# A change to a kernel

A Trainium2 kernel in Tile. Each change is traced through the code before it is run; then its result is given, and at the end why.

## The reference

~~~python
import numpy as np
import jax
import jax.numpy as jnp
def _softmax(x, axis=-1):
    return jax.nn.softmax(x, axis=axis)
def _gelu(x):
    return jax.nn.gelu(x, approximate=True)
def _silu(x):
    return jax.nn.silu(x)
def _sigmoid(x):
    return jax.nn.sigmoid(x)
def _layernorm(x, axis=-1, eps=1e-5):
    m = jnp.mean(x, axis=axis, keepdims=True)
    v = jnp.var(x, axis=axis, keepdims=True)
    return (x - m) / jnp.sqrt(v + eps)
def _scatter_add(tgt, idx, src, axis=0):
    return tgt.at[idx].add(src)
def _segment_sum(src, seg, n):
    return jax.ops.segment_sum(src, seg, n)
kernel_name = 'mk_gnn_preln_d1_gnn_64_194223'
def setup_inputs(seed: int = 0):
    np.random.seed(seed)
    _w = jnp.asarray
    def _rec_inputs():
        import jax
        import jax.numpy as jnp
        _gk = jax.random.key(seed)
        x = -0.000202 + 1 * jax.random.normal(jax.random.fold_in(_gk, 1), (100000, 64), jnp.float32)
        _s = jax.random.randint(jax.random.fold_in(_gk, 2), (1600000,), 0, 100000, jnp.int32)
        _d = jax.random.randint(jax.random.fold_in(_gk, 3), (1600000,), 0, 100000, jnp.int32)
        _loop = jnp.arange(100000, dtype=jnp.int32)
        src = jnp.concatenate([_s, _d, _loop])
        dst = jnp.concatenate([_d, _s, _loop])
        _o = jnp.argsort(dst, stable=True)
        src = src[_o]
        dst = dst[_o]
        return x, src, dst
    x, src, dst = _rec_inputs()
    def _L0_gnn_setup():
        import jax, jax.numpy as jnp
        import numpy as np
        V = 100000
        E = 1600000
        C_IN = 64
        C_OUT = 64
        key = jax.random.key(seed)
        k1, k2, k3, k4, k5 = jax.random.split(key, 5)
        features = jax.random.normal(k1, (V, C_IN), dtype=jnp.float32)
        src = jax.random.randint(k2, (E,), 0, V, dtype=jnp.int32)
        tgt = jnp.sort(jax.random.randint(k3, (E,), 0, V, dtype=jnp.int32))
        W = jax.random.normal(k4, (C_OUT, 2 * C_IN), dtype=jnp.float32) * (1.0 / np.sqrt(2 * C_IN))
        b = jax.random.normal(k5, (C_OUT,), dtype=jnp.float32) * 0.01
        return {'features': features, 'src': src, 'tgt': tgt, 'W': W, 'b': b}
    _L0_gnn_all = _L0_gnn_setup()
    _L0_gnn_in = {k: v for k, v in _L0_gnn_all.items() if k in ('W', 'b', )}
    del _L0_gnn_all
    return {
        "x": x,
        "src": src,
        "dst": dst,
        "L0_gnn_W": _L0_gnn_in["W"],
        "L0_gnn_b": _L0_gnn_in["b"],
    }
def reference(x, src, dst, L0_gnn_W, L0_gnn_b):
    import jax
    import jax.numpy as jnp
    def _L0_gnn_ref(features, src, tgt, W, b):
        import jax, jax.numpy as jnp
        import numpy as np
        V = 100000
        E = 1600000
        C_IN = 64
        C_OUT = 64
        num_v = features.shape[0]
        local = features[tgt]
        nbr = features[src]
        x = jnp.concatenate([local, nbr - local], axis=-1)
        y = jnp.einsum('ec,oc->eo', x, W) + b
        s = jax.ops.segment_sum(y, tgt, num_segments=num_v)
        cnt = jax.ops.segment_sum(jnp.ones((y.shape[0],), y.dtype), tgt, num_segments=num_v)
        cnt = cnt[:, None]
        return jnp.where(cnt > 0, s / jnp.maximum(cnt, 1.0), 0.0)
    h = jnp.maximum(_layernorm(x, axis=-1), 0.0)
    x = x + _L0_gnn_ref(h, src, dst, L0_gnn_W, L0_gnn_b)
    return x
~~~

## The kernel

This version passes the check below. Parts that the changes do not touch are left out, as marked.

~~~python
from contextlib import ExitStack, nullcontext
import numpy as np
import concourse.bacc as bacc
import concourse.bass as bass
import concourse.tile as tile
from concourse import mybir
from concourse._compat import with_exitstack
from concourse.bass import ds
from concourse.bass_utils import run_bass_kernel_spmd
from concourse.masks import make_identity
F32 = mybir.dt.float32
BF16 = mybir.dt.bfloat16
I32 = mybir.dt.int32
I16 = mybir.dt.int16
AF = mybir.ActivationFunctionType
ALU = mybir.AluOpType
AX = mybir.AxisListType
PSUM = bass.MemoryType.PSUM
DRAM = bass.MemoryType.DRAM
POOL = mybir.EngineType.Pool
SP = mybir.EngineType.SP
DVE = mybir.EngineType.DVE
P = 128
EPS = 1e-5
# ... lines 25 to 31 stand in the diff
LAG = 3
GATHER = 1230
STEP = 1300
GAP = 8
# ... lines 36 to 45 stand in the diff
SPILL = 128
PAD = 128
D = 4
NX = NT
BIAS = 0x30000000
END = 0x3A000000
H = 384
PIECE = 1536
COUNTS = 2
GAIN = 2.0 ** 40
PART = 1024
TG = 3
SUB = 8
def f32_of(bits):
    return float(np.array([bits], np.uint32).view(np.float32)[0])
def rows_of(v):
    return -(-(v + 2 * P) // (P * SUB)) * P * SUB
def nodes_per_step(npt):
    return max(t for t in range(4, 29, 4) if npt % t == 0)
def plan(v, e):
    wl = 1 << int(np.log2(82 * v / CH * 1.05))
    ew = wl - PAD
    turns = max(1, min((P // 2 - U0) // SB,
                       round((e - FIRST * CHUNK - 2 * U0 * ew) / (2 * SB * ew + KB * CHUNK))))
# ... lines 70 to 76 stand in the diff
    R, C = x.shape
    C1 = C + 1
    C3 = 3 * C
    CE = C3 + 1
    CT = C3 + 2
    NPT = R // P
    T = nodes_per_step(NPT)
    NW, EW = src_w.shape
    WL = EW + PAD
    SETS = NW // 2
    NCB = -(-V // CS)
    NHB = 2 * NCB
    CSH = CS // 2
    NS = NCB + NX
# ... lines 91 to 103 stand in the diff
    hb = dram.tile([R, C], F32, name="hb")
    h3 = dram.tile([RT, CT], BF16, name="h3")
    acc = dram.tile([R, C1], F32, name="acc")
    base_f = dram.tile([NMT, P], F32, name="base_f")
    base_i = dram.tile([NMT, P], I32, name="base_i")
    wb_d = dram.tile([NW, 1], I32, name="wb_d")
    ksort = dram.tile([NW * WL + NX * P, 1], I32, name="ksort")
    sr_d = dram.tile([SETS, NS, 2, P], I16, name="sr_d")
# ... lines 112 to 118 stand in the diff
    nc.gpsimd.iota(iota, pattern=[[1, P]], base=0, channel_multiplier=0,
                   allow_small_or_imprecise_dtypes=True)
    eps = consts.tile([P, 1], F32, name="eps")
    nc.vector.memset(eps, EPS)
    w_mean = consts.tile([P, 2, C], F32, name="w_mean")
    w_own = consts.tile([P, 2, C], F32, name="w_own")
    nc.vector.memset(w_mean, 0.0)
    nc.vector.memset(w_own, 0.0)
    for i in range(2):
        nc.sync.dma_start(w_own[i * C:i * C + C, i], wT[:C])
        nc.sync.dma_start(w_mean[i * C:i * C + C, i], wT[C:])
    nc.vector.tensor_sub(w_own, w_own, w_mean)
    base_b = consts.tile([P, NMT * P], F32, name="base_b")
    base_r = consts.tile([1, NMT * P], I32, name="base_r")
    pcol = consts.tile([P, 1], F32, name="pcol")
    nc.gpsimd.iota(pcol, pattern=[[0, 1]], base=0, channel_multiplier=1,
                   allow_small_or_imprecise_dtypes=True)
    wb_r = consts.tile([1, NW], I32, name="wb_r")
    turns = consts.tile([1, 2], I32, name="turns")
    ones = consts.tile([P, 1], F32, name="ones")
    nc.vector.memset(ones, 1.0)
    odd = consts.tile([P, 8], F32, name="odd")
    nc.vector.memset(odd, 0.0)
    x_v = x.rearrange("(p t) c -> p t c", p=P)
    hb_v = hb.rearrange("(p t) c -> p t c", p=P)
    h3_v = h3[:R].rearrange("(p t) c -> p t c", p=P)
# ... lines 145 to 162 stand in the diff
        xts = {}
        def load_x(t):
            if t < NPT:
                xts[t] = pre.tile([P, T, C], F32, name="xt", bufs=4)
                nc.sync.dma_start(xts[t], x_v[:, t:t + T])
        load_x(0)
        load_x(T)
        zeros = pre.tile([P, T, C1], F32, name="zeros", bufs=1)
        nc.gpsimd.memset(zeros, 0.0)
        for r in range(R, RT, P):
            n = min(P, RT - r)
            nc.scalar.dma_start(h3[r:r + n], zeros.rearrange("p t c -> p (t c)").bitcast(BF16)[:n, :CT])
        b_sb = pre.tile([P, C], F32, name="b_sb", bufs=1)
        nc.sync.dma_start(b_sb, b.to_broadcast([P, C]))
# ... lines 177 to 179 left out
        for i in range(3):
            nc.vector.tensor_copy(b_part, b_sb)
            nc.vector.tensor_sub(b_sb, b_sb, b_part)
            nc.vector.tensor_copy(b3[32 * i:32 * i + 1], b_part[32 * i:32 * i + 1, None, :].to_broadcast([1, 2, C]))
        ones3 = pre.tile([3 * 32, P], BF16, name="ones3", bufs=1)
        nc.vector.memset(ones3, 1.0)
        least = small.tile([P, NMT], F32, name="least", bufs=1)
        most = small.tile([P, NMT], F32, name="most", bufs=1)
        nc.vector.memset(least, 0.0)
        nc.vector.memset(most, 0.0)
        def bounds(m):
            n = min(P, NCH - m * P)
            d = pre.tile([P, CHUNK], I32, name="d")
            nc.sync.dma_start(d[:n], dst_p[m * P:m * P + n].rearrange("c p j -> c (p j)"))
            nc.vector.tensor_reduce(least[:n, m:m + 1], d[:n], axis=AX.X, op=ALU.min)
            if m == NMT - 1:
                nc.vector.scalar_tensor_tensor(d[:n], d[:n], float(V), d[:n], op0=ALU.is_lt, op1=ALU.mult)
            nc.vector.tensor_reduce(most[:n, m:m + 1], d[:n], axis=AX.X, op=ALU.max)
            if m < NMT - 1:
                return
            span = small.tile([P, NMT], F32, name="span", bufs=1)
            nc.vector.tensor_sub(span, most, least)
            nc.vector.tensor_reduce(odd[:, 0:1], span, axis=AX.X, op=ALU.max)
            nc.vector.tensor_scalar(odd[:, 0:1], odd[:, 0:1], float(P), None, op0=ALU.is_ge)
            l_ps = pre_ps.tile([NMT, P], F32, name="l_ps")
            nc.tensor.transpose(l_ps, least, ident)
            l_f = small.tile([NMT, P], F32, name="l_f", bufs=1)
# ... lines 207 to 213 left out
        for t in range(0, NPT, T):
            load_x(t + 2 * T)
            nc.sync.dma_start(acc_v[:, t:t + T], zeros)
            xt = xts.pop(t)
# ... lines 218 to 227 left out
            parts = pre.tile([P, T, CT], BF16, name="parts", bufs=3)
# ... lines 229 to 254 left out
    with tc.tile_pool(name="rows", bufs=5) as rows, \
            tc.tile_pool(name="index", bufs=2) as index, \
            tc.tile_pool(name="rows_ps", bufs=1, space=PSUM) as rows_ps:
        last = {}
        def number(at, engine, most):
            with tc.issue_after(last[engine].ins):
                return nc.values_load(at, engines=[engine], min_val=0, max_val=most)
        def behind():
            return tc.issue_after(last[DVE].ins) if DVE in last else nullcontext()
        later = []
        count = [0, 0]
        def add_later(due, add):
            later.append((count[0] + due, add))
        def add_now(all_of_them=False):
            while later and (all_of_them or (later[0][0] <= count[0] and count[0] - count[1] >= GAP)):
                later.pop(0)[1]()
                count[1] = count[0]
        def one_hot(out, numbers, n):
            shape = [out.shape[0], out.shape[1], n // D, D]
            nc.vector.tensor_tensor(out.rearrange("p k (a d) -> p k a d", d=D),
                                    numbers[:, :, None].to_broadcast(shape),
                                    upto[:shape[0], :n].rearrange("p (a d) -> p a d", d=D)[:, None].to_broadcast(shape),
                                    ALU.is_equal)
        def chunks(first, n, dynamic=None):
            def load(q):
                k = min(KG, n - q)
                at = slice(first + q, first + q + k) if dynamic is None else ds(dynamic + q, k)
                si = index.tile([P, KG, J], I32, name="si")
                nc.sync.dma_start(si[:, :k], src_p[at].rearrange("k p j -> p k j"))
                di = index.tile([P, KG, J], I32, name="di")
                nc.sync.dma_start(di[:, :k], dst_p[at].rearrange("k p j -> p k j"))
                rel = index.tile([P, KG, J], F32, name="rel", bufs=1)
                nc.vector.tensor_sub(rel[:, :k], di[:, :k], base_b[:, at][:, :, None].to_broadcast([P, k, J]))
# ... lines 288 to 294 stand in the diff
                if dynamic is None:
                    nc.gpsimd.indirect_dma_start(
                        out=acc, out_offset=bass.IndirectOffsetOnAxis(ap=rows_to, axis=0),
                        in_=sums, in_offset=None, compute_op=ALU.add)
                else:
                    at = number(base_r[0:1, ds(dynamic + q, 1)], POOL, V)
                    nc.gpsimd.dma_start(acc[ds(at, P)], sums, accum_op=ALU.add)
            ahead = load(0)
            before = None
            for q in range(n + 1):
                u = q % KG
                if q < n and u == 0:
                    si, near, to = ahead
                if q < n:
                    hot = rows.tile([P, J, P], BF16, name="hot", bufs=3)
                    nb = rows.tile([P, J, CT], BF16, name="nb")
                if before is not None:
                    ps = rows_ps.tile([P, CE], F32, name="ps")
                for j in range(J):
# ... lines 314 to 316 left out
                    if q < n:
                        last[POOL] = nc.gpsimd.indirect_dma_start(
                            out=nb[:, j], out_offset=None, in_=h3,
                            in_offset=bass.IndirectOffsetOnAxis(ap=si[:, u, j:j + 1], axis=0))
                        count[0] += 1
                    if before is not None:
                        nc.tensor.matmul(ps, lhsT=before[1][:, j], rhs=before[2][:, j, :CE], start=j == 0, stop=j == J - 1)
                    if q < n:
                        add_now()
                        yield
                if u == KG - 2 and q + 2 < n:
                    with behind():
                        ahead = load(q + 2)
                if before is not None:
                    sums = rows.tile([P, C1], F32, name="sums", bufs=LAG + 2)
                    with behind():
                        nc.vector.tensor_reduce(sums[:, :C], ps[:, :C3].rearrange("p (s c) -> p c s", s=3),
                                                axis=AX.X, op=ALU.add)
                        nc.vector.tensor_copy(sums[:, C:], ps[:, C3:])
                    add_later((LAG - 1) * J, lambda b=before[0], s=sums: addition(*b, s))
                if q < n:
                    before = ((q, to[:, u:u + 1]), hot, nb)
            add_now(True)
        def drain(events):
            for _ in events:
                pass
        def sort_windows(keys, piece, small, ps):
# ... lines 344 to 376 left out
            def merge(p, k):
# ... lines 378 to 395 left out
                parts = []
# ... lines 397 to 451 left out
            for t in range(len(tail) + 2 * regions):
                for i in range(regions):
                    q = t - 2 * i
                    if 0 <= q < len(tail):
                        if i < len(tail[q]):
# ... lines 457 to 459 left out
                            while due >= 1.0 and nth < NHB and around(nth + 1).stop <= ready:
                                count_next()
                                due -= 1.0
                            yield 2.083 * n + 290
                        if q == len(tail) - 1:
                            ready = min(span * (i + 1), WL)
                            a = span * i
                            if a < WL:
                                nc.sync.dma_start(
                                    ksort[:NW * WL].rearrange("(w l) o -> w (l o)", w=NW)[:, a:ready],
                                    keys[:, a:ready].bitcast(I32))
            assert ready == WL
            end = piece.tile([NX, P], F32, name="end", bufs=1)
            nc.vector.memset(end, f32_of(END))
            nc.sync.dma_start(ksort[NW * WL:].rearrange("(x s) o -> x (s o)", x=NX), end.bitcast(I32))
            lo = piece.tile([NW, NHB + 2], F32, name="lo", bufs=1)
            nc.gpsimd.iota(lo.rearrange("w (c q) -> w c q", q=2), pattern=[[step, NCB + 1], [step // 2, 2]], base=-H,
                           channel_multiplier=0, allow_small_or_imprecise_dtypes=True)
            nc.vector.tensor_scalar(lo, lo, 0.0, float(WL - L), op0=ALU.max, op1=ALU.min)
            here = NHB - (NHB - nth) // 2
            for c in range(here + 1, NHB + 1):
                if nth < here:
                    count_next()
                last[DVE] = nc.vector.tensor_scalar(junk[:, 1], keys[:, around(c)], f32_of(BIAS + (c * CSH << 10)), None, op0=ALU.is_lt,
                                        op1=ALU.add, accum_out=pos[:, c:c + 1])
                yield 1050
            while nth < here:
                count_next()
            nc.vector.tensor_scalar(pos[:, 1:nth + 1], pos[:, 1:nth + 1], 0.5, L / 2, op0=ALU.mult, op1=ALU.add)
            edge = piece.tile([NW, 4, NHB], F32, name="edge", bufs=1)
            mid = pos[:, 1:NHB + 1]
            nc.vector.tensor_scalar(edge[:, 0], mid, float(L), None, op0=ALU.is_ge)
            nc.vector.tensor_scalar(edge[:, 1], mid, 0.0, None, op0=ALU.is_le)
            nc.vector.tensor_scalar(edge[:, 2], lo[:, 1:NHB + 1], 0.0, None, op0=ALU.is_gt)
            nc.vector.tensor_mul(edge[:, 1], edge[:, 1], edge[:, 2])
            nc.vector.tensor_add(mid, mid, lo[:, 1:NHB + 1])
            size = piece.tile([NW, NHB + 1], F32, name="size", bufs=1)
            nc.vector.tensor_sub(size, pos[:, 1:], pos[:, :NHB + 1])
            nc.vector.tensor_scalar(odd[:NW, 2:3], size[:, NHB:], float(NX * P), None, op0=ALU.is_gt)
            nc.vector.tensor_reduce(odd[:NW, 3:5], edge[:, :2], axis=AX.X, op=ALU.max)
            par = small.tile([NW, 2], F32, name="par", bufs=1)
            par_i = piece.tile([NW, 1], I32, name="par_i", bufs=1)
            nc.vector.tensor_copy(par_i, pcol[:NW])
# ... lines 503 to 509 stand in the diff
            for q in range(2):
                nc.vector.scalar_tensor_tensor(at[:, :NCB, q], size[:, :NHB].rearrange("w (c q) -> w c q", q=2)[:, :, 0],
                                               par[:, q:q + 1], pos[:, :NHB].rearrange("w (c q) -> w c q", q=2)[:, :, q],
                                               op0=ALU.mult, op1=ALU.add)
                for i in range(NX):
                    nc.vector.tensor_scalar(at[:, NCB + i, q:q + 1], pos[:, NHB:NHB + 1], float(i * P + q * KS), None,
                                            op0=ALU.add)
# ... lines 517 to 552 stand in the diff
                kf = piece.tile([NW, SL, 2, KS], I32, name="kf", bufs=2)
                for c in range(m):
                    for q in range(2):
                        last[POOL] = nc.gpsimd.indirect_dma_start(
                            out=kf[:, c, q], out_offset=None, in_=ksort,
                            in_offset=bass.IndirectOffsetOnAxis(ap=at_i[:, c0 + c, q:q + 1], axis=0))
                kf = kf.rearrange("w c q s -> w (c q) s")[:, :2 * m]
                sr = piece.tile([NW, 2 * SL, KS], I32, name="sr", bufs=1)[:, :2 * m]
                nc.vector.tensor_scalar(sr, kf, 10, None, op0=ALU.logical_shift_right)
                nc.vector.tensor_tensor(sr, sr, first[:, c0:c0 + m].rearrange("w c q -> w (c q)")[:, :, None]
                                        .to_broadcast([NW, 2 * m, KS]), ALU.subtract)
                s16 = piece.tile([NW, 2 * SL, KS], I16, name="s16", bufs=2)
                nc.vector.tensor_scalar(s16[:, :2 * m], sr, float(2 * CS), -1.0, op0=ALU.min, op1=ALU.max)
                for i in range(2):
                    mine = s16.rearrange("(g i) (c q) s -> i g c q s", i=2, q=2)[i]
                    if mb:
                        for q in range(2):
                            nc.sync.dma_start(sr_d[:, c0:c0 + mb, i ^ q, q * KS:q * KS + KS], mine[:, :mb, q])
                    if mb < m:
                        nc.sync.dma_start(sr_d[:, c0 + mb:c0 + m, i], mine[:, mb:m].rearrange("g c q s -> g c (q s)"))
                nc.vector.tensor_scalar(kf, kf, 1, CH - 1, op0=ALU.logical_shift_right, op1=ALU.bitwise_and)
                df = piece.tile([NW, SL, P], F32, name="df", bufs=1)
                nc.scalar.copy(df.rearrange("w c s -> w (c s)")[:, :m * P], kf.rearrange("w c s -> w (c s)"))
                dt = piece.tile([P, SETS, SL, 2, NH, D], I16, name="dt", bufs=1)
                n4 = 512 // NW
                for c in range(0, m, n4):
                    n = min(n4, m - c)
                    t_ps = g_ps.tile([P, 512], F32, name="gp")
                    t_ps = t_ps[:, :n * NW].rearrange("p (c w) -> p c w", c=n)
                    for i in range(n):
                        nc.tensor.transpose(t_ps[:, i], df[:, c + i], ident[:NW, :NW])
                    for i in range(n):
                        for half in range(NH):
                            nc.scalar.activation(
                                dt[:, :, c + i, :, half],
                                t_ps[:, i].rearrange("p (g i) -> p g i", i=2)[:, :, :, None].to_broadcast([P, SETS, 2, D]),
                                AF.Copy, bias=-float(half * HALF))
                if m == SL:
                    nc.sync.dma_start(dt_d[c0 // SL].rearrange("p g i -> p (g i)"), dt.rearrange("p g c i h d -> p (g c i h d)"))
# ... lines 592 to 623 stand in the diff
            tabs, srs, dts, owns, beyond, ghots, dhots, gs = {}, {}, {}, {}, {}, {}, {}, {}
            def fetch(t):
                u, s = divmod(t, NE)
                if u >= n:
                    return
# ... lines 629 to 650 stand in the diff
                    nc.sync.dma_start(xs, xs_d[:, at])
                    xt = load.tile([P, 2 * NH, D], I16, name="xt", bufs=2)
                    nc.sync.dma_start(xt.rearrange("p i d -> p (i d)"), xt_d[:, at].rearrange("s w i -> s (w i)"))
                    rows_x = load.tile([P, 2, CT], BF16, name="rows_x", bufs=2)
                    beyond[u] = xs, xt, rows_x
                if s == (NE - 2 if late and u == 0 else NE // 3):
                    xs, xt, rows_x = beyond[u]
                    for i in range(2):
                        last[POOL] = nc.gpsimd.indirect_dma_start(
                            out=rows_x[:, i], out_offset=None, in_=h3,
                            in_offset=bass.IndirectOffsetOnAxis(ap=xs[:, i:i + 1], axis=0))
            def one_hots(t):
                u, s = divmod(t, NE)
                if u < n:
                    m = min(2, NS - s)
# ... lines 666 to 678 stand in the diff
                    if m < 2:
                        one_hot(dh[:, 1].rearrange("p i (h n) -> p (i h) n", h=NH), beyond[u][1], HALF)
                    for i in range(2):
                        ghots[t + i], dhots[t + i] = gh[:, i], dh[:, i]
            def pick(t):
                u, s = divmod(t, NE)
                if u < n and s < NS:
                    gp = g_ps.tile([P, 512], F32, name="gp")
                    gp = gp[:, :2 * CE].rearrange("p (i c) -> p i c", i=2)
# ... lines 688 to 698 stand in the diff
                    else:
                        nc.scalar.copy(gs[t], gp)
            def put(t):
                u, s = divmod(t, NE)
                for i in range(2):
                    for b in range(NT):
                        o = 2 * i + b // 2
                        nc.tensor.matmul(total[:, o, b % 2 * CE:b % 2 * CE + CE],
                                         lhsT=dhots[t][:, i, b * P:b * P + P],
                                         rhs=gs[t][:, i] if s < NS else beyond[u][2][:, i, :CE],
                                         start=s == 0 and b % 2 == 0, stop=s == NE - 1, skip_group_check=True)
                if s < NE - 1:
                    return
                whole = load.tile([P, NT, 2 * CE], F32, name="whole", bufs=1)
                for o in range(NT):
                    nc.scalar.copy(whole[:, o], total[:, o, :2 * CE])
                whole = whole.rearrange("p o (k c) -> p (o k) c", k=2)
                for i in range(2):
                    sums = load.tile([P, NT, C1], F32, name="wsums", bufs=4)
                    for b in range(NT):
                        nc.vector.tensor_reduce(sums[:, b, :C], whole[:, NT * i + b, :C3].rearrange("p (s c) -> p c s", s=3),
                                                axis=AX.X, op=ALU.add)
                    nc.vector.tensor_copy(sums[:, :, C:], whole[:, NT * i:NT * i + NT, C3:])
                    def addition(w=(base + u) * 2 + i, sums=sums):
                        at = number(wb_r[0:1, ds(w, 1)], POOL, V - CH)
                        nc.gpsimd.dma_start(acc[ds(at, CH)].rearrange("(b p) c -> p b c", p=P), sums, accum_op=ALU.add)
# ... lines 725 to 729 left out
            for t in range(0, n * NE, 2):
# ... lines 731 to 736 left out
                put(t + 1)
                yield
        slots = []
        with tc.tile_pool(name="few", bufs=1) as few:
            ev = chunks(0, PA)
            owed = 0.0
            def gathers(ns):
                nonlocal owed
                owed += ns
                while owed > 0:
                    next(ev, None)
                    owed -= GATHER
# ... lines 749 to 758 stand in the diff
            with tc.tile_pool(name="w_ps", bufs=1, space=PSUM) as wps:
                w_ps = wps.tile([1, P], F32, name="w_ps")
                nc.tensor.transpose(w_ps, worst, ident)
                w_all = few.tile([1, 1], F32, name="w_all")
                nc.vector.tensor_reduce(w_all, w_ps, axis=AX.X, op=ALU.max)
                nc.vector.tensor_copy(turns[:, 0:1], w_all)
                nc.vector.tensor_scalar_mul(turns[:, 1:2], w_all, float(NF))
            with tc.tile_pool(name="load", bufs=3) as load, tc.tile_pool(name="hots", bufs=3) as hots, \
                    tc.tile_pool(name="g_ps", bufs=2, space=PSUM) as g_ps, \
                    tc.tile_pool(name="a_ps", bufs=1, space=PSUM) as a_ps:
# ... lines 769 to 775 stand in the diff
                    gathers(2 * STEP)
                drain(ev)
                add_now(True)
                with tc.For_i(0, (SETS - U0) // SB, 1) as g:
                    ev = chunks(None, KB, PA + g * KB)
                    next(ev)
                    owed = 0.0
                    for _ in pairs(U0 + g * SB, SB):
                        owed += 2 * (KB * J - 1) / (SB * NE)
                        while owed > 0:
                            next(ev, None)
                            owed -= 1
                    drain(ev)
# ... lines 789 to 791 left out
    with tc.tile_pool(name="clear", bufs=1) as one:
# ... lines 793 to 797 left out
    with tc.tile_pool(name="any", bufs=2) as edge, tc.tile_pool(name="any_c", bufs=1) as one, \
            tc.tile_pool(name="any_ps", bufs=4, space=PSUM) as edge_ps:
        aside = one.tile([P, 1], F32, name="aside")
        nc.vector.tensor_scalar_add(aside, pcol, float(ASIDE))
        before = one.tile([P, P], F32, name="before")
        nc.vector.tensor_scalar(before, iota, pcol, None, op0=ALU.is_lt)
        with tc.For_i(0, n_slow, 1) as c:
            si = edge.tile([P, JA], I32, name="si")
            nc.sync.dma_start(si, src_a[ds(c, 1)].rearrange("o p j -> p (o j)"))
            di = edge.tile([P, JA], I32, name="di")
            nc.sync.dma_start(di, dst_a[ds(c, 1)].rearrange("o p j -> p (o j)"))
            dr = edge.tile([P, P, JA], I32, name="dr")
            nc.scalar.dma_start(dr.rearrange("q p j -> q (p j)"),
                                dst_a[ds(c, 1)].rearrange("o p j -> o (p j)").to_broadcast([P, P * JA]))
            nb = edge.tile([P, JA, CT], BF16, name="nb")
            for j in range(JA):
                nc.gpsimd.indirect_dma_start(
                    out=nb[:, j], out_offset=None, in_=h3,
                    in_offset=bass.IndirectOffsetOnAxis(ap=si[:, j:j + 1], axis=0))
            same = edge.tile([P, JA, P], BF16, name="same")
# ... lines 818 to 821 left out
            first = edge.tile([P, JA], F32, name="first")
            nc.vector.tensor_reduce(first, prior, axis=AX.X, op=ALU.add)
            nc.vector.tensor_scalar(first, first, 0.0, None, op0=ALU.is_equal)
            to = edge.tile([P, JA], F32, name="to")
# ... lines 826 to 832 left out
                sums = edge.tile([P, C1], F32, name="sums", bufs=4)
# ... lines 834 to 838 left out
    with tc.tile_pool(name="post", bufs=2) as post, tc.tile_pool(name="post_ps", bufs=2, space=PSUM) as post_ps:
# ... lines 840 to 842 left out
                loads[t] = tuple(post.tile([P, T, w], F32, name=name, bufs=3) for name, w in (("at", C1), ("ht", C), ("xo", C)))
# ... lines 844 to 847 left out
        for t in range(0, NPT, T):
            load_all(t + 2 * T)
            at, ht, xo = loads.pop(t)
# ... lines 851 to 873 left out
def kernel(x, src, dst, L0_gnn_W, L0_gnn_b):
    x, src, dst = np.asarray(x), np.asarray(src), np.asarray(dst)
    V, C = x.shape
# ... lines 877 to 905 left out
~~~

## The check

Each version is built for the chip and then run in the instruction-level simulator with its race detector on. The run must end, and the outputs must be finite and agree with the reference within bounds. A version can fail by a data race, a semaphore race, a deadlock, NaN or inf, wrong values, a read of memory that it has not written, or a refusal by the build. The simulator fills memory that was never written with NaN and refuses most reads of bytes that still belong to an earlier tile. Tile gives a tile its slot at its first write; tiles of one tag take their slots in the order in which the code first writes them, while other ready work may be reordered; a deadlock over slots is found when the kernel is built.

## Change 1, to the kernel above

~~~diff
--- before.py
+++ after.py
@@ -25,7 +25,7 @@
 J = 28
 CHUNK = P * J
 SB = 19
-KB = 99
+KB = 102
 U0 = 3
 KG = 16
 JH = 14
@@ -36,10 +36,9 @@
 JA = 16
 CH = 512
 NT = CH // P
-KP = 109
-KQ = 112
-NB = 3
-CS = 2 * KP * NB
+CS = 640
+NB = CS // P
+KH = P // 2
 KS = P // 2
 HALF = 256
 NH = CH // HALF
@@ -70,7 +69,7 @@
     nw = 2 * (U0 + turns * SB)
     chunks = -(-(e - nw * ew) // CHUNK)
     return wl, nw, max(chunks, turns * KB)
-FIRST = 79
+FIRST = 71
 @with_exitstack
 def gnn_preln(ctx: ExitStack, tc, x, src_w, dst_w, src_p, dst_p, src_a, dst_a, wT, b, out, V, E):
     nc = tc.nc
@@ -91,13 +90,14 @@
     NE = NS + 1
     SL = 6
     AHEAD = 8
+    NTB = -(-NCB // TG)
     RT = max(R, NCB * CS)
     NCH = src_p.shape[0]
     PA = NCH - (SETS - U0) // SB * KB
     NMT = -(-NCH // P)
     NF = src_a.shape[0]
     ASIDE = V + P
-    assert NCB % TG == 0 and (NHB - 1) * CSH + KQ * NB <= RT
+    assert NT == 4 and NB == 5 and CSH == 2 * P + KH
     assert 2 * C == P and NS % 2 == 1 and NW <= P and PA >= 0
     consts = ctx.enter_context(tc.tile_pool(name="consts", bufs=1))
     dram = ctx.enter_context(tc.tile_pool(name="dram", bufs=1, space=DRAM))
@@ -112,7 +112,7 @@
     dt_d = dram.tile([-(-NS // SL), P, SETS, SL * 2 * NH * D], I16, name="dt_d")
     xs_d = dram.tile([SPILL, NW], I32, name="xs_d")
     xt_d = dram.tile([SPILL, NW, NH * D], I16, name="xt_d")
-    tables = dram.tile([NCB // TG, KQ, TG * 2, NB * CT], BF16, name="tables")
+    tables = dram.tile([NTB, P, TG, NB * CT], BF16, name="tables")
     ident = consts.tile([P, P], F32, name="ident")
     make_identity(nc, ident)
     iota = consts.tile([P, P], F32, name="iota")
@@ -145,18 +145,16 @@
     acc_v = acc.rearrange("(p t) c -> p t c", p=P)
     out_v = out.rearrange("(p t) c -> p t c", p=P)
     cps = ctx.enter_context(tc.tile_pool(name="cps", bufs=1, space=PSUM))
-    c32 = cps.tile([P, (NB * P + HALF) // 2], I32, name="c32")
+    c32 = cps.tile([P, (NT * P + HALF) // 2], I32, name="c32")
     with tc.tile_pool(name="c16s", bufs=1) as c16s:
-        c16_s = c16s.tile([P, NB * P + HALF], I16, name="c16_s")
-        nc.gpsimd.iota(c16_s[:, :NB * P].rearrange("p (b s) -> p b s", b=NB), pattern=[[1, NB], [0, P]], base=0,
-                       channel_multiplier=NB)
-        nc.gpsimd.iota(c16_s[:, NB * P:], pattern=[[1, HALF]], base=0, channel_multiplier=0)
+        c16_s = c16s.tile([P, NT * P + HALF], I16, name="c16_s")
+        nc.gpsimd.iota(c16_s[:, :NT * P].rearrange("p (b s) -> p b s", b=NT), pattern=[[P, NT], [0, P]], base=0,
+                       channel_multiplier=1)
+        nc.gpsimd.iota(c16_s[:, NT * P:], pattern=[[1, HALF]], base=0, channel_multiplier=0)
         nc.vector.tensor_scalar(c32, c16_s.bitcast(I32), 0, None, op0=ALU.bitwise_or)
     c16 = c32.bitcast(I16)
-    who = c16[:, :NB * P].rearrange("p (b s) -> p b s", b=NB)
-    upto = c16[:, NB * P:]
-    who_own = consts.tile([P, NT, P], I16, name="who_own")
-    nc.gpsimd.iota(who_own, pattern=[[1, NT], [0, P]], base=0, channel_multiplier=NT)
+    who = c16[:, :NT * P].rearrange("p (b s) -> p b s", b=NT)
+    upto = c16[:, NT * P:]
     with tc.tile_pool(name="pre", bufs=2) as pre, tc.tile_pool(name="small", bufs=4) as small, \
             tc.tile_pool(name="pre_ps", bufs=1, space=PSUM) as pre_ps, \
             tc.tile_pool(name="st_ps", bufs=2, space=PSUM) as st_ps:
@@ -288,7 +286,7 @@
                 near = index.tile([P, KG, J, D], I16, name="near")
                 nc.vector.tensor_scalar(near[:, :k], rel[:, :k, :, None].to_broadcast([P, k, J, D]), float(2 * CH), None,
                                         op0=ALU.min)
-                to = index.tile([P, KG], I32, name="to")
+                to = index.tile([P, KG], I32, name="to", bufs=3)
                 nc.vector.tensor_scalar(to[:, :k], base_b[:, at], pcol, None, op0=ALU.add)
                 return si, near, to
             def addition(q, rows_to, sums):
@@ -503,7 +501,7 @@
             nc.vector.tensor_scalar(par_i, par_i, 1, None, op0=ALU.bitwise_and)
             nc.vector.tensor_copy(par[:, 0:1], par_i)
             nc.vector.tensor_scalar(par[:, 1:2], par[:, 0:1], -1.0, None, op0=ALU.mult)
-            row = piece.tile([NW, 1], F32, name="row", bufs=1)
+            row = small.tile([NW, 1], F32, name="row", bufs=1)
             nc.gpsimd.iota(row, pattern=[[0, 1]], base=0, channel_multiplier=WL,
                            allow_small_or_imprecise_dtypes=True)
             at = piece.tile([NW, NS, 2], F32, name="at", bufs=1)
@@ -517,36 +515,68 @@
             at_i = small.tile([NW, NS, 2], I32, name="at_i", bufs=1)
             nc.vector.tensor_scalar(at_i, at, row, None, op0=ALU.add)
             first = small.tile([NW, NS, 2], I32, name="first", bufs=1)
-            nc.gpsimd.iota(first, pattern=[[CS, NS], [CSH, 2]], base=BIAS >> 10, channel_multiplier=0)
+            nc.gpsimd.iota(first, pattern=[[CS, NS], [CSH - KH, 2]], base=BIAS >> 10, channel_multiplier=0)
             turned = piece.tile([NW, 2], F32, name="turned", bufs=1)
-            nc.vector.tensor_scalar(turned, par, float(CSH), None, op0=ALU.mult)
+            nc.vector.tensor_scalar(turned, par, float(CSH - KH), None, op0=ALU.mult)
             for q in range(2):
                 nc.vector.tensor_scalar(first[:, :NCB, q], first[:, :NCB, q], turned[:, q:q + 1], None, op0=ALU.add)
             nc.vector.memset(first[:, NCB:], (BIAS >> 10) + NCB * CS)
-            fit = edge[:, 2]
+            fit = small.tile([NW, NHB], F32, name="fit", bufs=1)
             nc.vector.tensor_scalar_min(fit, size[:, :NHB], float(KS))
-            over = piece.tile([NW, 2, NHB], F32, name="over", bufs=1)
-            nc.vector.tensor_sub(over[:, 0], size[:, :NHB], fit)
-            nc.vector.tensor_tensor_scan(over[:, 1], ones[:NW].to_broadcast([NW, NHB]), over[:, 0], 0.0,
-                                         op0=ALU.mult, op1=ALU.add)
-            nc.vector.tensor_scalar(odd[:NW, 5:6], over[:, 1, NHB - 1:], float(SPILL), None, op0=ALU.is_gt)
-            beyond = small.tile([NW, 2, SPILL], F32, name="beyond", bufs=1)
+            more = piece.tile([NW, NHB], F32, name="more", bufs=1)
+            nc.vector.tensor_sub(more, size[:, :NHB], fit)
+            over = small.tile([NW, NHB], F32, name="over", bufs=1)
+            nc.vector.tensor_tensor_scan(over, ones[:NW].to_broadcast([NW, NHB]), more, 0.0, op0=ALU.mult, op1=ALU.add)
+            nc.vector.tensor_scalar(odd[:NW, 5:6], over[:, NHB - 1:], float(SPILL), None, op0=ALU.is_gt)
+            slots[:] = at_i, first, row, fit, over
+            last.pop(DVE)
+        def find_beyond(piece):
+            _, _, row, fit, over = slots
+            beyond = piece.tile([NW, 2, SPILL], F32, name="beyond", bufs=1)
             xpos, xno = beyond[:, 0], beyond[:, 1]
+            upto_s = piece.tile([NW, NHB], F32, name="upto_s", bufs=1)
             for s in range(SPILL):
-                nc.vector.scalar_tensor_tensor(edge[:, 3], over[:, 1], float(s), fit, op0=ALU.is_le, op1=ALU.mult,
+                nc.vector.scalar_tensor_tensor(upto_s, over, float(s), fit, op0=ALU.is_le, op1=ALU.mult,
                                                accum_out=xpos[:, s:s + 1])
-                if s % 8 == 7:
-                    yield 8 * 450
-            nc.vector.tensor_scalar(xno, iota[:NW, :SPILL], over[:, 1, NHB - 1:], None, op0=ALU.is_ge)
+                if s % 16 == 15:
+                    yield
+            nc.vector.tensor_scalar(xno, iota[:NW, :SPILL], over[:, NHB - 1:], None, op0=ALU.is_ge)
             nc.vector.tensor_add(xpos, xpos, iota[:NW, :SPILL])
             nc.vector.tensor_scalar(xpos, xpos, row, float(KS), op0=ALU.add, op1=ALU.add)
             xin = piece.tile([NW, SPILL], F32, name="xin", bufs=1)
             nc.vector.tensor_scalar(xin, xno, -1.0, 1.0, op0=ALU.mult, op1=ALU.add)
             nc.vector.tensor_mul(xpos, xpos, xin)
-            slots[:] = at_i, first, beyond
-            last.pop(DVE)
+            b_ps = g_ps.tile([P, 512], F32, name="gp")
+            b_ps = b_ps[:, :2 * NW].rearrange("p (i w) -> p i w", i=2)
+            for i in range(2):
+                nc.tensor.transpose(b_ps[:, i], beyond[:, i], ident[:NW, :NW])
+            xat = piece.tile([P, NW], I32, name="xat", bufs=1)
+            nc.vector.tensor_copy(xat, b_ps[:, 0])
+            xno = piece.tile([P, NW], F32, name="xno", bufs=1)
+            nc.vector.tensor_copy(xno, b_ps[:, 1])
+            yield
+            kx = piece.tile([P, NW], I32, name="kx", bufs=1)
+            for w in range(NW):
+                last[POOL] = nc.gpsimd.indirect_dma_start(
+                    out=kx[:, w:w + 1], out_offset=None, in_=ksort,
+                    in_offset=bass.IndirectOffsetOnAxis(ap=xat[:, w:w + 1], axis=0))
+                if w % 8 == 7:
+                    yield
+            xs = piece.tile([P, NW], I32, name="xs", bufs=1)
+            nc.vector.tensor_scalar(xs, kx, 10, None, op0=ALU.logical_shift_right)
+            nc.vector.tensor_scalar(xs, xs, float(-(BIAS >> 10)), float(V), op0=ALU.add, op1=ALU.min)
+            nc.sync.dma_start(xs_d, xs)
+            nc.vector.tensor_scalar(kx, kx, 1, CH - 1, op0=ALU.logical_shift_right, op1=ALU.bitwise_and)
+            rx = piece.tile([P, NW], F32, name="rx", bufs=1)
+            nc.vector.scalar_tensor_tensor(rx, xno, float(2 * CH), kx, op0=ALU.mult, op1=ALU.add)
+            xt = piece.tile([P, NW, NH, D], I16, name="xt", bufs=1)
+            for half in range(NH):
+                nc.vector.tensor_scalar(xt[:, :, half], rx[:, :, None].to_broadcast([P, NW, D]), float(-half * HALF), None,
+                                        op0=ALU.add)
+            nc.sync.dma_start(xt_d.rearrange("s w i -> s (w i)"), xt.rearrange("s w h d -> s (w h d)"))
         def fill_slots(piece):
-            at_i, first, beyond = slots
+            at_i, first = slots[:2]
+            rest = find_beyond(piece)
             for c0 in range(0, NS, SL):
                 m = min(SL, NS - c0)
                 mb = min(max(NCB - c0, 0), m)
@@ -592,32 +622,9 @@
                 else:
                     nc.sync.dma_start(dt_d[c0 // SL][:, :, :m * 2 * NH * D],
                                       dt[:, :, :m].rearrange("p g c i h d -> p g (c i h d)"))
+                next(rest, None)
                 yield
-            b_ps = g_ps.tile([P, 512], F32, name="gp")
-            b_ps = b_ps[:, :2 * NW].rearrange("p (i w) -> p i w", i=2)
-            for i in range(2):
-                nc.tensor.transpose(b_ps[:, i], beyond[:, i], ident[:NW, :NW])
-            xat = piece.tile([P, NW], I32, name="xat", bufs=1)
-            nc.vector.tensor_copy(xat, b_ps[:, 0])
-            xno = piece.tile([P, NW], F32, name="xno", bufs=1)
-            nc.vector.tensor_copy(xno, b_ps[:, 1])
-            kx = piece.tile([P, NW], I32, name="kx", bufs=1)
-            for w in range(NW):
-                last[POOL] = nc.gpsimd.indirect_dma_start(
-                    out=kx[:, w:w + 1], out_offset=None, in_=ksort,
-                    in_offset=bass.IndirectOffsetOnAxis(ap=xat[:, w:w + 1], axis=0))
-            xs = piece.tile([P, NW], I32, name="xs", bufs=1)
-            nc.vector.tensor_scalar(xs, kx, 10, None, op0=ALU.logical_shift_right)
-            nc.vector.tensor_scalar(xs, xs, float(-(BIAS >> 10)), float(V), op0=ALU.add, op1=ALU.min)
-            nc.sync.dma_start(xs_d, xs)
-            nc.vector.tensor_scalar(kx, kx, 1, CH - 1, op0=ALU.logical_shift_right, op1=ALU.bitwise_and)
-            rx = piece.tile([P, NW], F32, name="rx", bufs=1)
-            nc.vector.scalar_tensor_tensor(rx, xno, float(2 * CH), kx, op0=ALU.mult, op1=ALU.add)
-            xt = piece.tile([P, NW, NH, D], I16, name="xt", bufs=1)
-            for half in range(NH):
-                nc.vector.tensor_scalar(xt[:, :, half], rx[:, :, None].to_broadcast([P, NW, D]), float(-half * HALF), None,
-                                        op0=ALU.add)
-            nc.sync.dma_start(xt_d.rearrange("s w i -> s (w i)"), xt.rearrange("s w h d -> s (w h d)"))
+            drain(rest)
             yield
         def pairs(base, n, late=None):
             total = a_ps.tile([P, NT, 512], F32, name="total")
@@ -629,22 +636,22 @@
                 if s < NS and s % SL == 0:
                     m = min(SL, NS - s)
                     srs[u, s // SL] = sr = load.tile([P, SL, 2, P], I16, name="srs", bufs=4)
-                    k = P if s + m > NCB else KQ
                     last[SP] = nc.sync.dma_start(
-                        sr[:k, :m].rearrange("p c i s -> p (c i s)"),
-                        sr_d[ds(base + u, 1), s:s + m].rearrange("o c i s -> o (c i s)").to_broadcast([k, m * 2 * P]))
+                        sr[:, :m].rearrange("p c i s -> p (c i s)"),
+                        sr_d[ds(base + u, 1), s:s + m].rearrange("o c i s -> o (c i s)").to_broadcast([P, m * 2 * P]))
                     dts[u, s // SL] = dt = load.tile([P, SL, 2 * NH, D], I16, name="dt", bufs=4)
                     nc.sync.dma_start(dt[:, :m].rearrange("p c i d -> p (c i d)"),
                                       dt_d[s // SL][:, ds(base + u, 1), :m * 2 * NH * D].rearrange("p o i -> p (o i)"))
                 if s < NCB and s % TG == 0:
-                    tabs[u, s // TG] = tab = load.tile([KQ, TG, 2, NB, CT], BF16, name="tab")
-                    nc.sync.dma_start(tab.rearrange("p c h b f -> p (c h b f)"), tables[s // TG].rearrange("p c x -> p (c x)"))
+                    m = min(TG, NCB - s)
+                    tabs[u, s // TG] = tab = load.tile([P, TG, NB, CT], BF16, name="tab")
+                    nc.sync.dma_start(tab[:, :m].rearrange("p c b f -> p (c b f)"),
+                                      tables[s // TG][:, :m].rearrange("p c x -> p (c x)"))
                 if s == 2 * SL:
                     owns[u] = load.tile([P, 2, NT, CT], BF16, name="own", bufs=1)
                     for i in range(2):
                         at = number(wb_r[0:1, ds((base + u) * 2 + i, 1)], SP, V - CH)
-                        nc.sync.dma_start(owns[u][:, i].rearrange("p b f -> p (b f)"),
-                                          h3[ds(at, CH)].rearrange("(p b) f -> p (b f)", p=P))
+                        nc.sync.dma_start(owns[u][:, i], h3[ds(at, CH)].rearrange("(b p) f -> p b f", p=P))
                 if s == (late if late and u == 0 else NE // 4):
                     at = ds((base + u) * 2, 2)
                     xs = load.tile([P, 2], I32, name="xs", bufs=2)
@@ -666,13 +673,13 @@
                     mb = min(max(NCB - s, 0), m)
                     c = s % SL
                     gh = hots.tile([P, 2, 2, NT, P], BF16, name="gh")
-                    for a, z, to, of, k in ((0, mb, NB, who, KP), (mb, m, NT, who_own, P)):
+                    for a, z, to in ((0, mb, NT - 1), (mb, m, NT)):
                         if a < z:
-                            shape = [k, 2 * (z - a), to, P]
+                            shape = [P, 2 * (z - a), to, P]
                             nc.vector.tensor_tensor(
-                                gh[:k, a:z, :, :to].rearrange("p c i b s -> p (c i) b s"),
-                                srs[u, s // SL][:k, c + a:c + z].rearrange("p c i s -> p (c i) s")[:, :, None, :].to_broadcast(shape),
-                                of[:k, None].to_broadcast(shape), ALU.is_equal)
+                                gh[:, a:z, :, :to].rearrange("p c i b s -> p (c i) b s"),
+                                srs[u, s // SL][:, c + a:c + z].rearrange("p c i s -> p (c i) s")[:, :, None, :].to_broadcast(shape),
+                                who[:, None, :to].to_broadcast(shape), ALU.is_equal)
                     dh = hots.tile([P, 2, 2, CH], BF16, name="dh")
                     one_hot(dh[:, :m].rearrange("p c i (h n) -> p (c i h) n", h=NH),
                             dts[u, s // SL][:, c:c + m].rearrange("p c i d -> p (c i) d"), HALF)
@@ -688,11 +695,17 @@
                     gs[t] = hots.tile([P, 2, CE], BF16, name="gs")
                     block = s < NCB
                     for i in range(2):
-                        row = tabs[u, s // TG][:KP, s % TG, i] if block else owns[u][:, i]
-                        k, n_ = (KP, NB) if block else (P, NT)
-                        for b in range(n_):
-                            nc.tensor.matmul(gp[:, i], lhsT=ghots[t][:k, i, b], rhs=row[:, b, :CE],
-                                             start=b == 0, stop=b == n_ - 1)
+                        if not block:
+                            parts = [(slice(0, P), b, owns[u][:, i, b]) for b in range(NT)]
+                        else:
+                            row = tabs[u, s // TG][:, s % TG]
+                            if i == 0:
+                                parts = [(slice(0, P), b, row[:, b]) for b in range(2)] + [(slice(0, KH), 2, row[:, 2])]
+                            else:
+                                parts = [(slice(KH, P), 0, row[:, 2])] + [(slice(0, P), b, row[:, b + 2]) for b in (1, 2)]
+                        for j, (k, b, of) in enumerate(parts):
+                            nc.tensor.matmul(gp[:, i], lhsT=ghots[t][k, i, b], rhs=of[k, :CE],
+                                             start=j == 0, stop=j == len(parts) - 1)
                     if block:
                         nc.scalar.copy(gs[t][:KS], gp[:KS])
                         nc.scalar.copy(gs[t][KS:], gp[KS:, ::-1])
@@ -749,10 +762,10 @@
             with tc.tile_pool(name="keys", bufs=1) as big, tc.tile_pool(name="piece", bufs=2) as piece, \
                     tc.tile_pool(name="sort_ps", bufs=2, space=PSUM) as ps:
                 for i, ns in enumerate(sort_windows(big.tile([NW, WL], F32, name="keys"), piece, few, ps)):
-                    for k in range((i - 40) * 4 // 5, (i - 39) * 4 // 5):
-                        if 0 <= k < NHB:
-                            nc.sync.dma_start(tables[k // (2 * TG), :, k % (2 * TG)],
-                                              h3[k * CSH:k * CSH + KQ * NB].rearrange("(p b) f -> p (b f)", b=NB))
+                    k, r = divmod(i - 40, 2)
+                    if 0 <= k < NCB and r == 0:
+                        nc.sync.dma_start(tables[k // TG, :, k % TG].rearrange("p (b f) -> p b f", b=NB),
+                                          h3[k * CS:(k + 1) * CS].rearrange("(b p) f -> p b f", b=NB))
                     gathers(ns)
             worst = few.tile([P, 1], F32, name="worst")
             nc.vector.tensor_reduce(worst, odd, axis=AX.X, op=ALU.max)
@@ -769,7 +782,6 @@
                 with tc.tile_pool(name="slots", bufs=2) as piece:
                     steps = pairs(0, U0, NE - AHEAD // 2)
                     for i, _ in enumerate(fill_slots(piece)):
-                        gathers(3 * GATHER if i > 2 else GATHER)
                         for _ in range(SL // 2 if 2 < i < -(-NS // SL) else 0):
                             next(steps)
                 for _ in steps:
~~~

### Trace

1. The diff, in order:
- Constants: KB 99→102, FIRST 79→71, CS 654→640, NB=5, KH=64; KP and KQ go.
- `NTB` and a new assertion; `tables` becomes [NTB, P, TG, NB*CT] in DRAM.
- `c32` (PSUM) grows; `who` becomes 128b+p; `who_own` goes.
- `to` gets bufs=3. `row`, `fit` and `over` move to `small`.
- `first` and `turned` use CSH-KH=256.
- The spill search becomes generator `find_beyond`, advanced inside `fill_slots`.
- `fetch`: `srs` on all partitions, new `tab` shape, `own` loaded as (b p).
- `one_hots`: three blocks of `who` for tables, four for own rows.
- `pick`: matmuls over partition slices 0:128, 0:64 and 64:128, into `gp`.
- Table copies run one per two sort events; `gathers` leaves the slot loop.

2. Sizes. With V=100000, `wl`=16384 and `ew`=16256. Turns = round((3300000-254464-97536)/(617728+365568)) = round(2.998) = 3, so NW=120. Chunks = ceil(1349280/3584) = 377, PA = 377-306 = 71. NCB=157, NS=161 (odd), NE=162, NHB=314. R=100352, RT=max(100352, 100480)=100480. The zero loop writes h3[100352:100480], and the last table block ends at 156*640+640=100480. All table source rows are written and in bounds.

3. Are all tables copied before `fetch` reads them? `k, r = divmod(i - 40, 2)` needs k=156 at i=352. The old version needed its k=305 at about i=421, and the sort now loses the spill search's 16 yields (128/8), leaving about 405 or more. The copy takes node b*128+p to partition p, block b. The last group holds one block, and `m = min(TG, NCB - s)` limits the load to it. Covered.

4. Do one-hots select the right rows? Half 0 has first=640c; nodes 0..319 give sr 0..319, matched by b=0,1 and by b=2 on p<64. A following key with sr 320..383 falls on p>=64 of b=2, excluded by `slice(0, KH)`. Half 1 has first=640c+256, sr 64..383. Ghot b=0, p>=64 is node 256+p, table block 2; b=1,2 are nodes 384+p and 512+p, `row[:, b + 2]` = blocks 3,4. Later keys have sr>=384, outside `who[:, None, :to]`. For odd windows `turned`=+256/-256 swaps the two, matching `i ^ q`. The values are right.

5. Own rows: `first` is BIAS part + NCB*CS, `owns` is loaded "(b p) f -> p b f", and `who`=128b+p over four blocks agrees. At s=156, mb=1 and m=2: c index 0 takes three blocks, index 1 takes four. Block 3 of a table one-hot is unwritten but never read. The key encoding is in left-out lines.

6. `find_beyond`: 8 yields in the search, one after the transposes, 15 in the gathers (120/8): 24. The 27 slot iterations call `next(rest, None)`, so the 25th call writes `xs_d` and `xt_d`, and `drain(rest)` follows. During slots, 24*3=72 steps cover t to 143; with AHEAD=8 fetch reaches about 151, below late=158. The `xs_d` read is therefore traced after its write. Group reads at iteration i reach about t=6i-4, group i-1, already written.

7. Names and lifetimes: `row`, `fit`, `over` sit in `few`, which outlives the sort pools; `slots[:]` holds all five and is unpacked in that order. `xpos`, `xno` are written for all 128 columns before the transposes. Each `gp` use there is consumed before the next allocation, so two slots suffice.

8. Space. `c32` is 384*4=1536 bytes, one bank; PSUM stays at 1+1+4+2 banks. In SBUF, `tab` falls 6984→5820 per buffer (three buffers) and `who_own` frees 1024; about 2.8 KB comes into the slots pool and 1.5 KB into `few`. There is no net growth worth a sum.

9. Removing `gathers` from the slot loop only leaves more chunk work to the later `gathers(2 * STEP)` calls and, if any is left, to `drain(ev)` before the dynamic loop. No wait disappears with it.

10. `pick`, matmul by matmul, s=0. `gp = gp[:, :2 * CE]` is 2*193*4=1544 bytes: both halves in one 2 KiB bank. Issue order for i=0: rows 0:128, rows 0:128, then `(slice(0, KH), 2, row[:, 2])`, K=64 at row 0. For i=1 the first is `(slice(KH, P), 0, row[:, 2])`, K=64 at row 64, then two full ones. Are the two K=64 matmuls safe next to each other? Operands are legal: both lhsT and rhs start at partition 64, which is a permitted row tile start.

11. They use disjoint row groups, 0-63 and 64-127, of one tiling mode. The Trainium skill's TensorE page says matmuls in distinct row groups run concurrently, starting about 4 ns apart. Its PSUM page says different row tiles may not access one PSUM bank at once, that software must synchronise them, and that such writes into one bank × quadrant raise a collision at 4 or more fp32 columns. Here each writes 193 columns to all four quadrants of the same bank.

12. Does any line order them? Both stand in the same `for i in range(2)` nest with no instruction between, on one engine. Tile gives two TensorE instructions in a bank queue order only, which is not enough across row tiles. Disjoint columns do not help, since the conflict is by bank. The first full matmul of i=1 comes after the conflicting one.

13. How often: t=0, a middle t=80 and t=156 all take the `block` branch with this pair. The old code used `[:KP]` = 109 rows, from partition 0 for every block matmul, so row tiles never differed. Own blocks (t=157..160) use full rows. The accumulation flags are fine: group i=0 is closed before i=1's start clears the bits.

14. Rest of `pick` and `put`: `gs` is copied with the reversed half as before, and `put` uses 128-row operands.

15. Weighing: layout, ordering of DRAM tables, space and slot use all close. One fault stands: adjacent K=64 matmuls from row tiles 0 and 64 writing the same `gp` bank with nothing ordering them, met at the first `pick`. The values themselves would be right, so the failure would be reported as a PSUM bank conflict. The doubt is whether the check models row-tile concurrency. The forecast is a data race.

Verdict before the run: it fails with a data race (chance of passing: 36 in 100).

### Result

The version failed with a data race.

~~~text
PsumBankConflict: PSUM bank conflict (core 0): PE WRITE(gp_13323) and the earlier PE WRITE(gp_13323) both use PSUM bank 2, partitions 0-31, and nothing orders them: the earlier instruction is PE instruction #4904 and engine PE is only synchronized with PE instructions through #4898. PSUM collision: two Tensor Engine matmuls from different row tiles (stationary operands at SBUF partitions 0 and 64, tiling mode 64x128) write the same PSUM bank quadrant (partitions 0-127 and 0-127) without ordering. The PE array runs different row tiles of one tiling mode concurrently; on trn2 this is NRT error 1004 (PSUM_COLLISION) at 4 or more fp32 columns per matmul and silently wrong sums at 1-2 columns.
Prior Instruction I-13327 :  PE Matmult out=[dt.float32@gp_13323_set:[[512, 128], [1, 193]]] in=[dt.bfloat16@tab_13309_set+388:[[2910, 64], [1, 193]], dt.bfloat16@gh_13319_set+256:[[2048, 64], [1, 128]]] start_tensor_calc=False stop_tensor_calc=True tile_size=(64, 128) tile_position=(0, 0) ldweights=False 
Current Instruction I-13328 :  PE Matmult out=[dt.float32@gp_13323_set+193:[[512, 128], [1, 193]]] in=[dt.bfloat16@tab_13309_set+186628:[[2910, 64], [1, 193]], dt.bfloat16@gh_13319_set+131584:[[2048, 64], [1, 128]]] start_tensor_calc=True stop_tensor_calc=False tile_size=(64, 128) tile_position=(64, 0) ldweights=False 
~~~

## Trying a fix

Steps 10 to 12 found it. I-13327 is half 0's `(slice(0, KH), 2, row[:, 2])` at partition 0, and I-13328 is half 1's `(slice(KH, P), 0, row[:, 2])` at partition 64. Both write `gp_13323`, bank 2. A repair must remove one row tile; half 1 needs no slice, because its `sr` starts at 64.

~~~diff
--- before.py
+++ after.py
@@ -703,5 +703,5 @@
                                 parts = [(slice(0, P), b, row[:, b]) for b in range(2)] + [(slice(0, KH), 2, row[:, 2])]
                             else:
-                                parts = [(slice(KH, P), 0, row[:, 2])] + [(slice(0, P), b, row[:, b + 2]) for b in (1, 2)]
+                                parts = [(slice(0, P), 0, row[:, 2])] + [(slice(0, P), b, row[:, b + 2]) for b in (1, 2)]
                         for j, (k, b, of) in enumerate(parts):
                             nc.tensor.matmul(gp[:, i], lhsT=ghots[t][k, i, b], rhs=of[k, :CE],
~~~

Half 1 becomes three full matmuls, so no row tile at partition 64 is left. Its sorted keys start at node 640c+320 and `first` is 640c+256, so `sr` never falls in 0 to 63: the added one-hot rows are zero, against written, finite table rows. Space and counts stay. Half 0 keeps its K=64 slice at partition 0. The risks are a mode change that the check refuses, or a later fault in the spill or table code. Chance of passing: 77 in 100.

The patched version passed the check.

The run confirms that widening half 1's first matmul to 128 rows cures the collision and keeps the values; the patched version was not run on a chip. That `sr` never falls in 0 to 63 rests partly on sort and count lines that are left out. The patch adds no wait and gives up only that one half-height slice. The try's sentence "A repair must remove one row tile" is too strong: something that orders the two matmuls, or a separate PSUM bank for each half, would also meet the rule. Half 0 still needs `slice(0, KH)`, and no other printed place needs mending.

## Why change 1 failed

Different row tiles of one tiling mode may not write one PSUM bank × quadrant without something that orders them. The message and the Trainium skill's PSUM page both state this. Before the change `[:KP]` protected these lines, since each block matmul read its rows from partition 0.

A chip would be harmed: the PSUM page measured error 1004 for such pairs at 4 or more columns.

The trace in hindsight. The forecast was right. Steps 10 to 12 decided it, and the message settles step 15's doubt "whether the check models row-tile concurrency". Recounted and confirmed: 2.998 turns, NW=120, 377 chunks, PA=71, i=352 for the last table copy, 24 yields, t to 143, 6984→5820 bytes. Step 3's old index "about i=421" comes out at i=422. Its "about 405 or more" yields rests on left-out sort lines, and step 5 leaves the key encoding to left-out lines. Step 4's range for half 1, "sr 64..383", is what allowed the slice to go there. The patched version keeps the table copies and the `xs_d` order, so those closures hold in the check.

To carry over. When a matmul operand is narrowed to a partition slice such as 0:64 or 64:128, check whether a matmul from another row tile of the same tiling mode writes the same PSUM bank × quadrant, even at other columns, with nothing that orders the two. If the slice is then widened to full rows, check which one-hot rows it had been masking.
